# A change to a kernel

A Trainium2 kernel in Tile. Each change is traced through the code before it is run; then its result is given, and at the end why.

## The inputs

From the reference program:

~~~python
kernel_name = 'mk_decoder_preln_d4_seqx_r8_8dcc5b'
~~~

The reference program's inputs, by name, type and shape:

~~~text
x: float32 [4, 512, 128]
ctx_1024: float32 [4, 77, 128]
mask_BxS2_bk0: bool [4, 77]
L0_attn_W_attn: float32 [128, 384]
L0_attn_b_attn: float32 [384]
L0_attn_W_proj: float32 [128, 128]
L0_attn_b_proj: float32 [128]
L0_attn_temperature: float32 [1]
L0_xattn_Wk: float32 [128, 128]
L0_xattn_Wv: float32 [128, 128]
L0_xattn_bv: float32 [128]
L0_xattn_Wq: float32 [128, 128]
L0_xattn_bq: float32 [128]
L0_xattn_Wo: float32 [128, 128]
L0_xattn_bo: float32 [128]
L0_ffn_gate_w: float32 [16, 128]
L0_ffn_gate_bias: float32 [16]
L0_ffn_Wg: float32 [16, 64, 128]
L0_ffn_Wu: float32 [16, 64, 128]
L0_ffn_Wd: float32 [16, 128, 64]
L0_ffn_Ws_g: float32 [128, 128]
L0_ffn_Ws_u: float32 [128, 128]
L0_ffn_Ws_d: float32 [128, 128]
L1_attn_wq: float32 [128, 128]
L1_attn_wk: float32 [128, 128]
L1_attn_wv: float32 [128, 128]
L1_attn_wo: float32 [128, 128]
L1_attn_bo: float32 [128]
L1_xattn_w_sim: float32 [384]
L1_xattn_b_sim: float32 [1]
L1_xattn_W_qv: float32 [512, 128]
L1_xattn_b_qv: float32 [128]
L1_ffn_router_w: float32 [64, 128]
L1_ffn_e_bias: float32 [64]
L1_ffn_gate_w: float32 [64, 128, 64]
L1_ffn_up_w: float32 [64, 128, 64]
L1_ffn_down_w: float32 [64, 64, 128]
L1_ffn_sh_gate_w: float32 [128, 256]
L1_ffn_sh_up_w: float32 [128, 256]
L1_ffn_sh_down_w: float32 [256, 128]
L2_attn_W: float32 [128, 384]
L2_xattn_rms_scale: float32 [128]
L2_xattn_q_w: float32 [4, 128, 32]
L2_xattn_kv_w: float32 [2, 1, 128, 32]
L2_xattn_out_w: float32 [4, 32, 128]
L2_ffn_Wq: float32 [16, 128, 64]
L2_ffn_Wk: float32 [16, 128, 64]
L2_ffn_Wv: float32 [16, 8, 128, 64]
L2_ffn_Wo: float32 [16, 8, 64, 128]
L2_ffn_Wsel_v: float32 [16, 8, 128]
L2_ffn_Wsel_o: float32 [16, 8, 128]
L2_ffn_ln1_g: float32 [128]
L2_ffn_ln1_b: float32 [128]
L2_ffn_ln2_g: float32 [128]
L2_ffn_ln2_b: float32 [128]
L2_ffn_W1: float32 [128, 512]
L2_ffn_b1: float32 [512]
L2_ffn_W2: float32 [512, 128]
L2_ffn_b2: float32 [128]
L3_attn_Wq: float32 [128, 128]
L3_attn_Wk: float32 [128, 128]
L3_attn_Wv: float32 [128, 128]
L3_xattn_w_q: float32 [128, 1024]
L3_xattn_w_k: float32 [128, 1024]
L3_xattn_w_v: float32 [128, 1024]
L3_xattn_w_o: float32 [1024, 128]
L3_ffn_gate_w: bfloat16 [32, 128]
L3_ffn_bias: float32 [32]
L3_ffn_W1: bfloat16 [32, 128, 64]
L3_ffn_W3: bfloat16 [32, 128, 64]
L3_ffn_W2: bfloat16 [32, 64, 128]
L3_ffn_sw1: bfloat16 [64, 128]
L3_ffn_sw3: bfloat16 [64, 128]
L3_ffn_sw2: bfloat16 [128, 64]
~~~

## The kernel

This version passes the check below. Parts that the changes do not touch are left out, as marked.

~~~python
import math
from contextlib import ExitStack
import ml_dtypes
import numpy as np
import concourse.bacc as bacc
import concourse.bass as bass
import concourse.tile as tile
from concourse import bass_isa, mybir
from concourse.bass_utils import run_bass_kernel_spmd
from concourse.masks import make_identity
F32 = mybir.dt.float32
BF16 = mybir.dt.bfloat16
# ... lines 13 to 17 left out
PSUM = bass.MemoryType.PSUM
P = 128
B, S, D = 4, 512, 128
NT = B * S // P
TB = S // P
L = 77
# ... lines 24 to 29 left out
class Pack:
    def __init__(self):
        self.parts, self.at, self.n = [], {}, 0
    def add(self, name, a):
        a = np.asarray(a)
        a = a.reshape(a.shape[0], -1)
        self.at[name] = (a.shape[0], self.n, a.shape[1])
        self.parts.append(a)
        self.n += a.shape[1]
    def array(self):
        out = np.zeros((P, self.n), self.parts[0].dtype)
        for (rows, at, cols), a in zip(self.at.values(), self.parts):
            out[:rows, at : at + cols] = a
        return out
def col(v):
    return np.asarray(v).reshape(-1, 1)
def row(v):
    return np.asarray(v).reshape(1, -1)
def rep(v):
    v = np.asarray(v).reshape(1, -1)
# ... lines 50 to 52 left out
def pairs_out(w):
    w = np.asarray(w)
    e, i, d = w.shape
    return w.reshape(e // 2, 2 * i, d).transpose(1, 0, 2)
def expert_packs(packs, stage, wg, wu, wd, sg, su, sd):
    n, i = wd.shape[1], sg.shape[1]
    units = [(f"s{c // P}", sg[:, c : c + P], su[:, c : c + P], sd[c : c + P]) for c in range(0, i, P)]
    units += [(f"{u}", wg.reshape(P, n, P)[:, u], wu.reshape(P, n, P)[:, u], wd[:, u]) for u in range(n)]
    parts = -(-len(units) // UNITS)
    for k in range(parts):
        p = packs[f"{stage}.{k}"] = Pack()
# ... lines 64 to 71 left out
def in_parts(a, n):
    out = []
    for _ in range(n):
# ... lines 75 to 77 left out
def position_rows():
# ... lines 79 to 84 left out
        for j, at in enumerate(in_parts(pos, 2)):
# ... lines 86 to 89 left out
    return q.reshape(24, 16 * S), k.reshape(27, 4 * S)
def pack_all(inp):
    f32 = np.float32
    packs = {}
    p = packs["const"] = Pack()
# ... lines 95 to 98 left out
    p.add("fill", -np.concatenate(parts).astype(f32).reshape(3, 1))
# ... lines 100 to 105 left out
    p.add("ctxT", ctx.reshape(B * L, D).T)
# ... lines 107 to 110 left out
    one, zero = np.ones((32, S), f32), np.zeros((32, S), f32)
    p.add("cos", np.tile(np.concatenate([c, c, one]), (2, 1)))
    p.add("sin", np.tile(np.concatenate([-s, s, zero]), (2, 1)))
    p = packs["l0_attn.qk"] = Pack()
# ... lines 115 to 120 left out
    p.add("temp", np.broadcast_to(inp["L0_attn_temperature"].reshape(1, 1), (P, 1)))
    p = packs["l0_attn.vo"] = Pack()
    wp = np.zeros((4, 4, 32, D), f32)
    wp[:, :, :8] = inp["L0_attn_W_proj"].reshape(4, 4, 8, D)
    p.add("wp", wp.reshape(4, P, D).transpose(1, 0, 2))
    bv = np.zeros((4, 4, 32), f32)
    bv[:, :, :8] = bias[256:].reshape(4, 4, 8)
    p.add("bv", bv.reshape(4, P).T)
    p.add("bp", row(inp["L0_attn_b_proj"]))
    p = packs["s1"] = Pack()
    for n in ("Wk", "Wv", "Wq", "Wo"):
        p.add(n, inp["L0_xattn_" + n].T)
# ... lines 133 to 135 left out
    p.add("gate", inp["L0_ffn_gate_w"].T)
    p.add("gate_bias", rep(inp["L0_ffn_gate_bias"]))
    expert_packs(
        packs, "l0_ffn",
        pairs_in(inp["L0_ffn_Wg"].transpose(0, 2, 1)), pairs_in(inp["L0_ffn_Wu"].transpose(0, 2, 1)),
        pairs_out(inp["L0_ffn_Wd"].transpose(0, 2, 1)),
        inp["L0_ffn_Ws_g"].T, inp["L0_ffn_Ws_u"].T, inp["L0_ffn_Ws_d"].T,
    )
    p = packs["s2"] = Pack()
    p.add("wq", inp["L1_attn_wq"].T)
    p.add("wk", inp["L1_attn_wk"].T)
    p.add("wv", inp["L1_attn_wv"].T)
    p.add("wo", inp["L1_attn_wo"].T)
    p.add("bo", rep(inp["L1_attn_bo"]))
    p.add("w", inp["L1_xattn_w_sim"].reshape(3, D).T)
    p.add("b", inp["L1_xattn_b_sim"].reshape(1, 1))
    p.add("W", inp["L1_xattn_W_qv"].reshape(4, D, D).transpose(1, 0, 2))
    p.add("bqv", rep(inp["L1_xattn_b_qv"]))
    p.add("gate", inp["L1_ffn_router_w"].T)
    p.add("gate_bias", rep(inp["L1_ffn_e_bias"]))
    expert_packs(
        packs, "l1_ffn",
# ... lines 158 to 160 left out
    p = packs["s3"] = Pack()
    p.add("w", inp["L2_attn_W"])
    turn = np.concatenate([np.arange(16, 32), np.arange(16)])
# ... lines 164 to 166 left out
    p.add("qr", qw[..., turn])
    p.add("k", np.tile(kw, (1, 4)))
    p.add("kr", np.tile(kw[:, turn], (1, 4)))
    p.add("v", np.tile(vw, (1, 4)))
    p.add("o", inp["L2_xattn_out_w"].reshape(P, D))
# ... lines 172 to 181 left out
    for hp in range(8):
        h = slice(2 * hp, 2 * hp + 2)
        p = packs[f"l2_ffn.qkv{hp}"] = Pack()
        for n, key in (("q", "L2_ffn_Wq"), ("k", "L2_ffn_Wk")):
            p.add(n, inp[key][h].transpose(1, 0, 2))
        p.add("v", inp["L2_ffn_Wv"][h].transpose(2, 0, 1, 3))
        p = packs[f"l2_ffn.o{hp}"] = Pack()
        p.add("o", inp["L2_ffn_Wo"][h].transpose(0, 2, 1, 3).reshape(P, 8, D))
    p = packs["s4"] = Pack()
    p.add("W1", inp["L2_ffn_W1"])
    p.add("W2", inp["L2_ffn_W2"].reshape(4, P, D).transpose(1, 0, 2))
    p.add("b1", inp["L2_ffn_b1"].reshape(4, P).T)
    p.add("b2", col(inp["L2_ffn_b2"]))
    p.add("g1", col(inp["L2_ffn_ln1_g"]))
    p.add("c1", col(inp["L2_ffn_ln1_b"]))
    p.add("g2", rep(inp["L2_ffn_ln2_g"]))
# ... lines 198 to 208 stand in the diff
    p.add("gate", inp["L3_ffn_gate_w"].T)
    expert_packs(
        packs, "l3_ffn",
        pairs_in(inp["L3_ffn_W1"]), pairs_in(inp["L3_ffn_W3"]), pairs_out(inp["L3_ffn_W2"]),
        inp["L3_ffn_sw1"].T, inp["L3_ffn_sw3"].T, inp["L3_ffn_sw2"].T,
    )
    return packs
class Weights:
    def __init__(self, t, at):
        self.t, self.at = t, at
    def __getitem__(self, name):
        rows, at, cols = self.at[name]
        return self.t[:rows, at : at + cols]
class Net:
    SLOTS, SLOT = 4, 1280
    def __init__(self, ctx, tc, packs, dram, feed):
        self.tc, self.nc = tc, tc.nc
        self.packs, self.dram = packs, dram
        self.feed, self.loaded = feed, []
        self.stay = {}
        self.turn = 0
        self.puts = []
        self.last = []
        self.chunks, self.sums = {}, {}
# ... lines 233 to 237 left out
        self.away = pool("away", 1, space=bass.MemoryType.DRAM)
# ... lines 239 to 245 left out
        self.want(0)
        self.const = self.load("const", k, "const")
        self.want(1)
# ... lines 249 to 260 left out
        nc.gpsimd.affine_select(
            out=self.causal, in_=self.causal, pattern=[[-1, P]], compare_op=ALU.is_ge,
            fill=-BIG, base=0, channel_multiplier=1,
        )
    def pool(self, name, bufs=1, right=False):
# ... lines 266 to 268 left out
    def banks(self, ctx, **tags):
        assert sum(tags.values()) <= 8
        self.ps = ctx.enter_context(self.tc.tile_pool(name="ps", bufs=1, space=PSUM, reuse_waits="tile"))
        self.tags = tags
    def bank(self, tag, shape, dt=F32):
        tag = tag if tag in self.tags else "mm"
        return self.ps.tile(list(shape), dt, tag=tag, name=tag, bufs=self.tags[tag])
    def mm(self, shape=(P, 512)):
        return self.bank("mm", shape)
    def sm(self, shape=(P, 512)):
        return self.bank("s", shape)
    def acc(self, shape=(P, 512)):
        return self.bank("acc", shape)
    def load(self, name, pool, tag, cols=None, dt=F32):
        at, n = self.packs[name]
        src = self.dram[name]
        t = pool.tile([P, cols or n], dt, tag=tag, name="w_" + name.replace(".", "_"))
        cast = src.dtype != dt
        (self.nc.gpsimd if cast else self.nc.sync).dma_start(t[:, :n], src)
        return Weights(t, at)
# ... lines 289 to 292 left out
    def want(self, i):
        while len(self.loaded) <= min(i, len(self.feed) - 1):
            self.loaded.append(self.load(self.feed[len(self.loaded)], self.wpool, "w", self.SLOT))
    def pack(self, i, name):
        if name in self.stay:
            return self.stay[name]
        assert self.feed[i] == name, (self.feed[i], name)
        self.want(i)
        return self.loaded[i]
    def weave(self, dense, chain=(), every=1.0, lead=0, ahead=0):
        chain, due, urgent = iter(chain), -lead, True
        for _ in dense:
            due += 1
            while due >= every:
                with self.tc.high_priority(offset=ahead) if ahead and urgent else ExitStack():
                    urgent = next(chain, None) != "later"
                due -= every
        for _ in chain:
            pass
# ... lines 312 to 319 left out
    def lagged(self, items, *phases):
        for r in range(len(items) + max(lag for _, lag in phases)):
            for phase, lag in phases:
                if 0 <= r - lag < len(items):
                    phase(*items[r - lag])
                    yield
    def dot(self, out, *pairs):
        for i, (lhsT, rhs) in enumerate(pairs):
            self.nc.tensor.matmul(out, lhsT=lhsT, rhs=rhs, start=i == 0, stop=i == len(pairs) - 1)
    def move(self, out, in_):
        self.turn ^= 1
        if self.turn:
            self.nc.vector.tensor_copy(out, in_)
        else:
            self.nc.scalar.copy(out, in_)
    def tt(self, out, a, b, op):
        self.nc.vector.tensor_tensor(out, a, b, op)
    def tokens(self, b):
        return self.xT[:, b * S : (b + 1) * S]
    def tile_of(self, t):
        return self.xT[:, t * P : (t + 1) * P]
# ... lines 341 to 382 left out
    def norm(self, b, rms=False):
        nc = self.nc
        mv = self.moments(lambda j: self.x[:, TB * b + j, :], TB, self.small, "ln")
        yield
        rstd = self.small.tile([P, TB], F32, tag="rstd", name="rstd")
        self.rsqrt(rstd, mv[:, :, 1], 1e-5)
        if rms:
            r, s = (self.small.tile([P, TB], F32, tag="rms", name="rms") for _ in range(2))
            self.tt(r, rstd, rstd, ALU.mult)
            self.tt(r, r, mv[:, :, 1], ALU.mult)
            self.rsqrt(s, r, 1e-6)
            self.tt(rstd, rstd, s, ALU.mult)
        yield
        nmr = self.small.tile([P, TB], F32, tag="nmr", name="nmr")
        self.scaled_rows(self.rows_of(self.xn, b), self.rows_of(self.x, b), mv, rstd, nmr)
        yield
        t = self.sm((P, TB, P))
        for j in range(TB):
            nc.tensor.transpose(t[:, j, :], self.xn[:, TB * b + j, :], self.ident)
        nc.scalar.copy(self.tokens(b), t.rearrange("p j t -> p (j t)"))
        yield
    def less_maxima(self, ps, n, pool, bufs, m=None):
# ... lines 405 to 417 left out
    def keys_first4(self, ins, pool, bufs):
# ... lines 419 to 423 left out
        nc.scalar.copy(eT, t[:L].rearrange("l j q -> l (j q)"))
# ... lines 425 to 428 left out
    def top2(self, v, pool, tag, bufs=1):
# ... lines 430 to 445 left out
    def router(self, group, W, E, pool, m):
        nc = self.nc
        n = TB * len(group)
        one = lambda shape, name: pool.tile(shape, F32, tag=name, name=name, bufs=1)
        ps = self.sm((P, n, E))
        for t in range(n):
            self.dot(ps[:, t, :], (self.tile_of(TB * group[0] + t), W["gate"]))
# ... lines 453 to 458 left out
    def allowed_groups(self, sb, G, TG, pool):
        nc = self.nc
        T, E = sb.shape[1], sb.shape[2]
        n = E // G
        one = lambda shape, name: pool.tile(shape, F32, tag=name, name=name, bufs=1)
# ... lines 464 to 466 left out
        gs = one([P, T, G], "gs")
        self.tt(gs.unsqueeze(3), hi, lo, ALU.add)
        other = gs.unsqueeze(2).to_broadcast([P, T, G, G])
        own = gs.unsqueeze(3).to_broadcast([P, T, G, G])
        gt, eq = one([P, T, G, G], "ggt"), one([P, T, G, G], "geq")
# ... lines 472 to 474 left out
        tri = self.const[f"tri{G}"].unsqueeze(1).to_broadcast([P, T, G * G])
# ... lines 476 to 478 left out
        rank = one([P, T, G], "rank")
# ... lines 480 to 483 left out
        self.tt(v, v, rank.unsqueeze(3).to_broadcast([P, T, G, n]), ALU.add)
        yield
    def topk(self, sb, E, k, pool, m):
        nc = self.nc
        T = sb.shape[1]
        one = lambda shape, name: pool.tile(shape, F32, tag=name, name=name, bufs=1)
        m8, hit = one([P, T, 8], "m8"), one([P, T, E + 8], "hit")
        for t in range(T):
# ... lines 492 to 495 left out
        for t in range(T):
            nc.vector.match_replace(hit[:, t, :], m8[:, t, :], sb[:, t, :], -PAD)
        yield
        m["hit"] = one([P, T, E], "chosen")
        nc.vector.tensor_scalar(m["hit"], hit[:, :, :E], -PAD, None, ALU.is_equal)
    def scaled(self, w, pool, floor=None, eps=0.0, scale=1.0):
        nc = self.nc
        T, E = w.shape[1], w.shape[2]
        s = pool.tile([P, T], F32, tag="wsum", name="wsum", bufs=1)
# ... lines 505 to 512 left out
        self.tt(w, w, s.unsqueeze(2).to_broadcast([P, T, E]), ALU.mult)
    def spread(self, w, group, away, pool):
        nc = self.nc
        T, E = w.shape[1], w.shape[2]
        wp = pool.tile([P, T, E], F32, name="w_halves", tag="w_halves", bufs=1)
# ... lines 518 to 521 left out
        for i, b in enumerate(group):
# ... lines 523 to 527 left out
            nc.sync.dma_start(away[b], wT)
# ... lines 529 to 542 left out
    def capped(self, b, W, pool, m):
        nc = self.nc
        E = 32
        one = lambda shape, name: pool.tile(shape, F32, tag=name, name=name, bufs=1)
# ... lines 547 to 553 left out
        before = one([P, TB, E], "before")
# ... lines 555 to 564 left out
        for t in range(TB):
            self.dot(pp[:, t, :], (self.const["upper"], hit[:, t, :]), (self.ones, before[:, t, :]))
# ... lines 567 to 569 left out
    def tokens_in_three(self, b, pool):
        nc = self.nc
        self.x3 = x3 = pool.tile([P, 3, S], BF16, name="x3", bufs=1)
        rest = pool.tile([P, S], F32, name="x_rest", bufs=1)
        nc.scalar.copy(x3[:, 0], self.tokens(b))
        self.tt(rest, self.tokens(b), x3[:, 0], ALU.subtract)
        yield
        nc.scalar.copy(x3[:, 1], rest)
        self.tt(x3[:, 2], rest, x3[:, 1], ALU.subtract)
        yield
    def route_dense(self, b, W, pool):
# ... lines 581 to 591 left out
        t = self.bank("s", [3 * E, S], BF16)
# ... lines 593 to 595 left out
        nc.scalar.copy(self.w3T, t)
        yield
    def route_slots(self, b, W, pool):
# ... lines 599 to 601 left out
        one = lambda shape, name: pool.tile(shape, F32, tag=name, name=name, bufs=1)
# ... lines 603 to 605 left out
        nc.vector.scalar_tensor_tensor(
            code, m["place"], float(E), self.const["slot1"].unsqueeze(1).to_broadcast([P, TB, E]), ALU.mult, ALU.add
# ... lines 608 to 627 left out
        same = one([P, TB, K, E], "same")
# ... lines 629 to 640 left out
        for _ in range(min(n, len(self.puts))):
# ... lines 642 to 647 left out
    def empty_slots(self, pool):
        E, K, R = 32, 4, D + 2
        self.gap = pool.tile([P, 8], F32, name="gap", bufs=1)
        self.slots = self.away.tile([E * CAP, R], F32, name="slots")
        self.back = self.away.tile([3 * S * K, D], F32, name="back")
        rows = pool.tile([3 * E, E], F32, name="own_rows", bufs=1)
        self.pick3 = pool.tile([3 * E, E, 64], BF16, name="pick3", bufs=1)
        at = lambda i: self.ident[: 3 * E, i * E : i * E + E]
        self.nc.gpsimd.tensor_tensor(rows, at(0), at(1), ALU.add)
        self.nc.gpsimd.tensor_tensor(rows, rows, at(2), ALU.add)
        yield
        self.nc.scalar.copy(self.pick3, rows.unsqueeze(2).to_broadcast([3 * E, E, 64]))
        yield
        none = pool.tile([P, 8, R], F32, name="none_rows", bufs=1)
        zero = none[:, :, :D]
        self.nc.gpsimd.memset(none, 0.0)
        nowhere = none[:, :, D + 1]
        self.nc.vector.tensor_scalar(nowhere.bitcast(I32), nowhere, float(1 << 20), None, ALU.add)
        rows = self.slots.rearrange("(g p n) d -> g p n d", p=P, n=8)
        for g in range(4):
            self.nc.sync.dma_start(rows[g], none)
        rows = self.back.rearrange("(g p n) d -> g p n d", p=P, n=8)
        for g in range(6):
            self.nc.sync.dma_start(rows[g], zero)
        yield
    def slot_experts(self, base, pool):
        nc = self.nc
        H = D // 2
        units = {}
        for i, (name, _, routed) in enumerate(self.units_of("l3_ffn", None)):
# ... lines 678 to 683 left out
        def turn(q):
# ... lines 685 to 714 left out
            y = pool.tile([P, 2, 2, D], F32, tag="made", name="made", bufs=6)
# ... lines 716 to 737 left out
        yield from self.lagged([(q,) for q in range(8)], (turn, 0), (inner_turn, 1), (inner, 0), (down, 1))
    def shared_rows(self, b, W, pool):
        nc = self.nc
        H = D // 2
# ... lines 742 to 777 left out
        at = []
# ... lines 779 to 782 left out
    def ffn(self, stage, group, E, base, pool):
        nc = self.nc
        packs = self.units_of(stage, group)
        blocks = [packs[i : i + 2] for i in range(0, len(packs), 2)]
        away = self.chunks[stage]
# ... lines 788 to 805 left out
        at = base
        for k, blk in enumerate(blocks):
            Ws = [self.pack(at + i, n) for i, (n, _, _) in enumerate(blk)]
            at += len(blk)
            ahead = at + len(blocks[k + 1]) - 1 if k + 1 < len(blocks) else at + 1
# ... lines 811 to 844 left out
    def dense_rows(self, b, pool, ahead=5):
        nc = self.nc
        y = self.sums["l3_ffn", b] = pool.tile([P, S], F32, name="y", bufs=1)
# ... lines 848 to 883 left out
    def l0_attn(self, pool, W, Wo):
        nc, tc = self.nc, self.tc
        one = lambda shape, name, dt=F32: pool.tile(shape, dt, name=name, bufs=1)
# ... lines 887 to 914 left out
        items = [(b, g) for b in range(B) for g in range(4)]
        made, ys, stacks = {}, {}, {}
        def project(b):
            xb = self.tokens(b)
            pq, pk = self.mm(), self.mm()
            self.dot(pq, (W["wq"], xb))
            self.dot(pk, (W["wk"], xb))
            q, k = (pool.tile([P, S], F32, tag=n, name=n, bufs=1) for n in "qk")
# ... lines 923 to 937 left out
            kd = [self.away.tile([16, 24, S], BF16, name=f"k_parts{b}_{c}") for c in range(3)]
# ... lines 939 to 949 left out
        def load(b, g):
            qd, kd = stacks[b]
            for c in range(3):
                r = slice(24 * c, 24 * c + 24)
                nc.sync.dma_start(qs[g][r], qd[4 * g : 4 * g + 4].rearrange("h r t -> r h t"))
                nc.sync.dma_start(ks[g][r], kd[c][4 * g : 4 * g + 4].rearrange("h r t -> r h t"))
# ... lines 956 to 1011 left out
        def values(b, g):
# ... lines 1013 to 1036 left out
        def rounds(first, last):
# ... lines 1038 to 1045 left out
            for r in range(first, last):
# ... lines 1047 to 1052 left out
                ahead = project(now[0] + 1) if now and now[1] == 1 and now[0] + 1 < B else iter(())
# ... lines 1054 to 1097 left out
    def l0_xattn(self, b, W, pool):
# ... lines 1099 to 1102 left out
        pq = self.sm()
# ... lines 1104 to 1134 left out
    def l1_attn(self, b, W, pool):
# ... lines 1136 to 1140 left out
        pq, pk = self.sm(), self.sm((P, TB, D))
# ... lines 1142 to 1162 left out
        for j0 in range(0, TB, 2):
# ... lines 1164 to 1190 left out
        nc.vector.tensor_scalar(r, self.const["ctxT"], w[:, 2:3], w[:, 0:1], ALU.mult, ALU.add)
# ... lines 1192 to 1250 left out
    def l2_attn(self, b, W, pool, n):
# ... lines 1252 to 1258 left out
        pq = self.sm()
# ... lines 1260 to 1262 left out
        pk = self.sm()
# ... lines 1264 to 1288 left out
        yield from self.norm(b, rms=True)
    def l2_context(self, W, pool, work):
        nc = self.nc
        H = 4
        one = lambda shape, name: pool.tile(shape, F32, tag=name, name=name, bufs=1)
# ... lines 1294 to 1323 left out
        kb, vo = one([P, B, H, L], "kb"), one([L, H, B, D], "vo")
# ... lines 1325 to 1347 left out
    def l2_xattn(self, b, W, pool, n):
        nc = self.nc
        H = 4
        kb, vo, fill = self.x2
# ... lines 1352 to 1368 left out
        for j0 in range(0, TB, 2):
# ... lines 1370 to 1391 left out
    def keep_two(self, s, pool, n):
        nc = self.nc
        r = s.shape[1]
        _, lo = self.top2(s, pool, "k2", n)
# ... lines 1396 to 1417 left out
    def l2_gates(self, b, W, gv, away, pool, n):
        nc = self.nc
        H, E = 16, 8
# ... lines 1421 to 1436 left out
    def l2_ffn(self, pool, gv, y, away, passes, feed, wants, late):
# ... lines 1438 to 1440 left out
        sums = [pool.tile([P, 32], F32, name=f"sums{i}") for i in range(2)]
# ... lines 1442 to 1446 left out
        made = {}
        def project(t):
            if t == n:
                return []
            b, hp = passes[t]
# ... lines 1452 to 1454 left out
            def rope():
                qk = pool.tile([P, 2, S], F32, tag="qk", name="qk")
                r = pool.tile([P, 2, S], F32, tag="roped", name="roped", bufs=2)
                ps = [self.mm(), self.mm()]
                for i, w in enumerate("qk"):
                    self.dot(ps[i], (W[w], self.tokens(b)))
                nc.scalar.mul(qk[:, 0], ps[0], 0.125)
                nc.scalar.copy(qk[:, 1], ps[1])
                for i, scale in enumerate((0.125, 1.0)):
                    nc.vector.scalar_tensor_tensor(r[:, i], ps[i], scale, self.const["cos"], ALU.mult, ALU.mult)
                for to in (0, 16, 64, 80):
                    at = to ^ 16
                    nc.sync.dma_start(other[to : to + 16], qk[at : at + 16])
                made[t]["q"], made[t]["k"] = r[:, 0], r[:, 1]
                made[t]["r"] = r
            def rope_rest():
                r = made[t]["r"]
                self.tt(other, other, self.const["sin"].unsqueeze(1).to_broadcast([P, 2, S]), ALU.mult)
                self.tt(r, r, other, ALU.add)
            gx = {}
            def value(j, hl):
                if hl == 0:
                    gx[j] = pool.tile([P, 2, E, 64], F32, tag="gvx", name="gvx", bufs=2)
                pv = self.mm((P, E, 64))
                self.dot(
                    pv.rearrange("p e i -> p (e i)"),
                    (self.tile_of(TB * b + j), W["v"][:, hl * 512 : hl * 512 + 512]),
                )
                at = (2 * hp + hl) * E
# ... lines 1484 to 1490 left out
            steps = [lambda j=j, hl=hl: value(j, hl) for j in range(TB) for hl in range(2)]
            return [rope] + steps[:4] + [rope_rest] + steps[4:]
        def attend(t):
            b, hp = passes[t]
            m = made[t]
# ... lines 1496 to 1498 left out
            def spread(part):
                c = m["c", part] = pool.tile([P, 2, S], F32, tag="c", name="c", bufs=4)
                for hl in range(2):
                    at = (2 * hp + hl) * E + 2 * part
                    src = away[b, at : at + 2].rearrange("e s -> (e s)")
# ... lines 1504 to 1507 left out
            def score(*at):
                for i in at:
                    ss = [self.mm() for _ in range(2)]
                    for hl in range(2):
                        r = slice(64 * hl, 64 * hl + 64)
                        self.dot(ss[hl], (m["q"][r, i * P : i * P + P], m["k"][r, :]))
                    es[i] = [self.exps(ss[hl], den[:, TB * hl + i : TB * hl + i + 1], pool, 6) for hl in range(2)]
            def turn(i):
                for hl in range(2):
                    p = self.mm((P, TB, P))
                    for j in range(TB):
                        nc.tensor.transpose(p[:, j, :], es[i][hl][:, j * P : j * P + P], self.ident)
                    nc.scalar.copy(eT[hl][:, :, i * P : i * P + P], p)
# ... lines 1521 to 1534 left out
            def values():
                spread(1)
                po = self.mm()
# ... lines 1538 to 1543 left out
                self.tt(po, po, m.pop("d"), ALU.mult)
                m["o"] = po
            return [
                (lambda: score(0, 1), 4), (lambda: turn(0), 1), (lambda: score(2, 3), 1), (lambda: turn(1), 2),
                (invert, 0), (lambda: turn(2), 2), (lambda: turn(3), 2), (spread_sums, 1), (values, 4),
            ]
        def finish(t):
            if t < 0:
                return []
            b, hp = passes[t]
            m, W = made.pop(t), self.pack(feed[t][1], f"l2_ffn.o{hp}")
            acc = self.mm()
            hs = {}
            def expert(e):
# ... lines 1558 to 1562 left out
                if e > 0:
                    nc.tensor.matmul(
                        acc, lhsT=W["o"][:, (e - 1) * D : e * D], rhs=hs.pop(e - 1), start=e == 1, stop=e == E
                    )
                if e == E:
                    if hp == 0:
                        nc.scalar.copy(y[b], acc)
# ... lines 1570 to 1572 left out
        def rounds(first, last):
# ... lines 1574 to 1577 left out
            for t in range(first, last):
                if t in wants:
                    self.want(wants[t])
                done, new = finish(t - 1), project(min(t + 1, n))
                if t in late:
                    fill = done + [lambda: self.want(late[t])] + new
# ... lines 1584 to 1595 left out
    def merged(self, *lists):
        at = [((i + 0.5) / len(steps), n, step) for n, steps in enumerate(lists) for i, step in enumerate(steps)]
        return [step for _, _, step in sorted(at, key=lambda a: a[:2])]
    def emit(self, main, fill):
        total, done, passed = sum(w for _, w in main), 0, 0
# ... lines 1601 to 1609 left out
    def l2_dense(self, b, yT, W, pool):
# ... lines 1611 to 1628 left out
        py = self.sm()
# ... lines 1630 to 1635 left out
        nc.scalar.copy(z, self.turned(yT))
# ... lines 1637 to 1642 left out
        yield from self.norm(b)
# ... lines 1644 to 1651 left out
    def l3_attn(self, W, pool, gv, y):
        nc = self.nc
        one = lambda shape, name: pool.tile(shape, F32, name=name)
        q, k = one([P, 3, S], "q"), one([P, 3, S], "k")
        v = [self.rows_of(gv, b) for b in range(B)]
        at = [0, 512, 896, 1152, 1280]
# ... lines 1658 to 1662 left out
        nc.gpsimd.affine_select(
            out=below, in_=later, pattern=[[-1, P]], compare_op=ALU.is_gt, fill=0.0, base=0, channel_multiplier=1,
        )
        def project(b):
            xb = self.tokens(b)
            to = b % 3
            ps = self.mm()
            self.dot(ps, (W["Wq"], xb))
            nc.scalar.mul(q[:, to], ps, 1.0 / math.sqrt(D))
            yield
            ps = self.mm((P, 4, D))
            for c in range(4):
                self.dot(ps[:, c, :], (xb[:, c::4], W["Wk"]))
            by = nc.vector.tensor_copy if b == 3 else nc.scalar.copy
            by(k[:, to], ps.rearrange("p c d -> p (c d)"))
            yield
        def value(b):
            ps = self.mm((P, TB, D))
            for j in range(TB):
                self.dot(ps[:, j, :], (self.tile_of(TB * b + j), W["Wv"]))
            nc.scalar.copy(v[b], ps)
# ... lines 1684 to 1688 left out
        def masked(b, tails):
            ps = self.mm((P, TB, D))
# ... lines 1691 to 1694 left out
        def score(b, j):
            s = self.mm()[:, : wide[j]]
            self.dot(s, (k[:, b % 3, j * P : j * P + P], q[:, b % 3, j * P :]))
            return s
        def three():
            for j in range(TB):
                c, w, m = slice(at[j], at[j + 1]), wide[j], lse[j]
                over = lambda a: a.unsqueeze(1).to_broadcast([P, 2, w])
                for b in range(3):
                    nc.scalar.copy(e[:, b, c], score(b, j))
# ... lines 1705 to 1724 left out
            for j in range(TB):
                c, w = slice(at[j], at[j + 1]), wide[j]
# ... lines 1727 to 1731 left out
                nc.gpsimd.affine_select(
                    out=p, in_=p, pattern=[[0, 3], [1, P]], compare_op=ALU.is_ge, fill=0.0, base=0, channel_multiplier=-1,
                )
                p = lse[j][:, :P]
                nc.gpsimd.affine_select(
                    out=p, in_=p, pattern=[[1, P]], compare_op=ALU.is_ge, fill=1e4, base=0, channel_multiplier=-1,
                )
                yield
        def attended(b, p):
            ps = self.mm((P, TB, D))
# ... lines 1742 to 1744 left out
        def pairs(a, by_row):
            ts = [self.mm((P, 2, P)) for _ in range(2)]
# ... lines 1747 to 1754 left out
        def scaled(out, a, r, m):
            for j in range(2):
                for i, by in ((j, nc.scalar), (2 + j, nc.vector)):
                    c = slice(i, i + 1)
# ... lines 1759 to 1762 left out
        def tokens_of(b):
            rows, to = self.rows_of(self.xn, b), self.tokens(b)
            ts = pairs(rows, False)
            nc.scalar.copy(to[:, : S // 2], ts[0].rearrange("p j t -> p (j t)"))
            nc.vector.tensor_copy(to[:, S // 2 :], ts[1].rearrange("p j t -> p (j t)"))
        def last(b, D_, keys, pool):
# ... lines 1769 to 1773 left out
            t = self.mm((P, TB, P))
# ... lines 1775 to 1793 left out
            self.add_rows(0, kept.pop())
            for f in range(4):
                ph = self.mm()
# ... lines 1797 to 1803 left out
            py = self.mm()
# ... lines 1805 to 1808 left out
            ps = self.mm()
            for _ in range(4):
# ... lines 1811 to 1826 left out
            xb = self.tokens(b)
            pk, pq = self.mm((P, 4, D)), self.mm()
            for i in range(4):
                self.dot(pk[:, i, :], (xb[:, i::4], W["Wk"]))
            self.dot(pq, (W["Wq"], xb))
            nc.vector.tensor_copy(k[:, b % 3], pk.rearrange("p c d -> p (c d)"))
            nc.scalar.mul(q[:, b % 3], pq, 1.0 / math.sqrt(D))
# ... lines 1834 to 1839 left out
            cols = [slice(at[j], at[j + 1]) for j in range(TB)]
# ... lines 1841 to 1852 left out
            rest_of = slice(at[1], at[-1])
            nc.gpsimd.tensor_tensor(e[:, 2, rest_of], e[:, 2, rest_of], rest[:, rest_of], ALU.mult)
            self.add_rows(0, ps)
            pb, p1, p2 = attended(b, part), attended(1, e[:, 1]), attended(2, e[:, 2])
            scaled(
                self.rows_of(self.xn, 0), self.rows_of(self.x, 0),
                *factors(self.moments(lambda j: self.x[:, j, :], TB, self.small, "nr"))
            )
            self.add_rows(b, ps3)
            self.add_rows(b, pb)
            tokens_of(0)
            self.add_rows(1, p1)
            self.add_rows(2, p2)
            return self.xn[:, TB - 1, :1]
# ... lines 1867 to 1889 stand in the diff
                po = self.bank("f", (P, B, D))
                r = slice(64 * h, 64 * h + 64)
                for b in range(B):
                    self.dot(po[:L, b, :], (vT[r, b * L : b * L + L], Wo["o"][r, c]))
                nc.scalar.copy(vo[:, h], po[:L])
            nc.sync.dma_start(vd[2 * hp * L : 2 * (hp + 1) * L].rearrange("(h l) b d -> l h b d", l=L), vo)
# ... lines 1896 to 1936 stand in the diff
                made[b, "e"] = pool.tile([P, TB, 16, L], F32, tag="heads", name="heads", bufs=2)
            for i, s in enumerate(es):
                s = s.rearrange("p (j h) l -> p j h l", j=2)
                e = made[b, "e"][:, 2 * i : 2 * i + 2, 2 * hp : 2 * hp + 2, :]
                m, r = (pool.tile([P, 2, 2], F32, tag=t, name=t, bufs=8) for t in ("sm_m", "sm_s"))
                wide = lambda a: a.unsqueeze(3).to_broadcast([P, 2, 2, L])
                nc.vector.tensor_reduce(m, s, AX.X, ALU.max)
                self.tt(e, s, wide(m), ALU.subtract)
                nc.scalar.activation(e, e, AF.Exp)
                nc.vector.tensor_reduce(r, e, AX.X, ALU.add)
                nc.vector.reciprocal(r, r)
                nc.gpsimd.tensor_tensor(e, e, wide(r), ALU.mult)
                if (b, hp) not in items[-2:]:
                    self.put(2 if i and b == B - 1 else 1)
        def turn(b, hp):
            e = made[b, "e"].rearrange("p j h l -> p j (h l)")
            for i in blocks[hp]:
                r0, r1 = rows[i]
                t = self.mm((P, TB, P))
                for j in range(TB):
                    nc.tensor.transpose(t[: r1 - r0, j, :], e[:, j, r0:r1], self.ident)
                eT = pool.tile([P, S], F32, tag="eT", name="eT", bufs=4)
                nc.scalar.copy(eT[: r1 - r0], t[: r1 - r0].rearrange("l j q -> l (j q)"))
                made[b, i] = eT
        def values(b, hp):
            if hp == 0:
                accs[b] = self.acc()
            for i in blocks[hp]:
                n = rows[i][1] - rows[i][0]
                nc.tensor.matmul(
                    accs[b], lhsT=vo[:n, i, b, :], rhs=made.pop((b, i))[:n], start=i == 0, stop=i == len(rows) - 1,
                )
# ... lines 1969 to 1975 stand in the diff
def chained(*chains):
    for c in chains:
        yield from c
def some(steps, n):
    for _ in range(n):
        if next(steps, steps) is steps:
            return
        yield
def build(nc, packs, dram):
    first, second = GROUPS
    of = lambda stage: [n for n in packs if n.startswith(stage + ".") and n[-1].isdigit()]
    f2 = [f"l2_ffn.{kind}{hp}" for hp in range(8) for kind in ("qkv", "o")]
    feed = ["l0_attn.qk", "l0_attn.vo"]
    by_pass = [f"l2_ffn.qkv{i % 8}" for i in range(16)], [f"l2_ffn.o{i % 8}" for i in range(16)]
    one_by_one = [by_pass[0][0]]
    for i in range(15):
        one_by_one += [by_pass[0][i + 1], by_pass[1][i]]
    one_by_one.append(by_pass[1][15])
# ... lines 1994 to 2000 stand in the diff
    with tile.TileContext(nc) as tc, ExitStack() as ctx:
        net = Net(ctx, tc, packs, dram, feed)
        both = lambda group, chain: net.turns(*[chain(b) for b in group])
        pools = {}
        def open_pool(name, right=False):
            pools[name] = ExitStack()
            return pools[name].enter_context(net.pool(name, right=right))
        close_pool = lambda name: pools.pop(name).close()
        def banks(**tags):
            if "banks" in pools:
# ... lines 2011 to 2015 left out
        banks(mm=7, s=1)
        for _ in net.norm(0):
            pass
        rounds = net.l0_attn(a0, *[net.pack(i, feed[i]) for i in range(2)])
        w1 = net.load("s1", s1, "w")
        net.weave(rounds(0, 7), chained(net.norm(1), net.norm(2), net.norm(3), net.l0_context(s1, w1)), 4)
        net.want(at["l0a"] + 1)
# ... lines 2023 to 2025 left out
        net.weave(rounds(7, 11), net.l0_xattn(0, w1, s1), 2.5)
        net.weave(rounds(11, 19), chained(net.l0_xattn(1, w1, s1), net.route("l0_ffn", first, w1, s1)), 2.5)
# ... lines 2028 to 2030 left out
        net.weave(net.ffn("l0_ffn", first, 16, at["l0a"], ff), chain1(second), 0.41)
        close_pool("s1")
        s2 = open_pool("s2", right=True)
        w2 = net.load("s2", s2, "w")
        def chain2(group):
            yield from both(group, lambda b: chained(net.l1_attn(b, w2, s2), net.l1_xattn(b, w2, s2)))
            yield from net.route("l1_ffn", group, w2, s2)
        x3c = open_pool("x3c")
        net.weave(
            net.turns(net.ffn("l0_ffn", second, 16, at["l0b"], ff), net.l3_context(x3c)),
            chained(net.l1_context(s2, w2), chain2(first)), 0.48, 3,
        )
        close_pool("x3c")
        net.weave(net.ffn("l1_ffn", first, 64, at["l1a"], ff), chain2(second), 0.97, 3)
# ... lines 2045 to 2048 left out
        away = net.away.tile([B, 128, S], F32, name="gates")
        s3 = open_pool("s3", right=True)
        w3 = net.load("s3", s3, "w")
        def chain3(b, pool, n):
            yield from net.l2_attn(b, w3, pool, n)
            yield from net.l2_xattn(b, w3, pool, n)
            yield from net.l2_gates(b, w3, gv, away, pool, n)
        work = open_pool("s3w", right=True)
        net.weave(
            net.ffn("l1_ffn", second, 64, at["l1b"], ff),
            chained(net.l2_context(w3, s3, work), both(first, lambda b: chain3(b, work, 2))), 0.48, 3,
        )
        net.flush()
        for b in second:
            net.add_columns(b, net.sums.pop(("l1_ffn", b)))
        close_pool("ff")
        close_pool("s3w")
        f2 = open_pool("f2")
        work = open_pool("s3w", right=True)
        banks(mm=7, s=1)
        passes = [(b, hp) for hp in range(8) for b in first]
        passes += [(b, hp) for b in second for hp in range(8)]
        l2, split = at["l2"], at["l2"] + 16
        where = [(l2 + 2 * hp, l2 + 2 * hp + 1) for _, hp in passes[:16]]
        where += [(split + max(2 * i - 1, 0), split + min(2 * i + 2, 31)) for i in range(16)]
        wants = {t: where[t][0] + 2 for t in range(0, 16, 2)}
        wants.update({15: split + 1, 16: split + 2})
        wants.update({t: split + min(2 * (t - 16) + 3, 31) for t in range(17, 32)})
        rounds = net.l2_ffn(f2, gv, y, away, passes, where, wants, {16: split + 3})
        net.weave(rounds(0, 15), chained(*[chain3(b, work, 1) for b in second]), 3.3)
        close_pool("s3w")
        close_pool("s3")
        s4 = open_pool("s4", right=True)
        w4 = net.load("s4", s4, "w")
        dense = lambda b: net.l2_dense(b, y[b], w4, s4)
        a3 = open_pool("a3", right=True)
        project, three, last = net.l3_attn(w4, a3, gv, y)
# ... lines 2086 to 2092 stand in the diff
            last(3, w4, lambda: net.l3_keys(x3c), a3b)
        close_pool("a3b")
        close_pool("a3")
        close_pool("s4")
        close_pool("gates")
        s5 = open_pool("s5", right=True)
# ... lines 2099 to 2105 stand in the diff
        def onto_x3(b):
            net.add_columns(b, net.sums.pop(("l3_xattn", b)))
            yield
            yield from net.norm(b)
# ... lines 2110 to 2121 stand in the diff
        net.add_columns(3, net.sums.pop(("l3_xattn", 3)))
        close_pool("x3")
        close_pool("x3c")
        ff = open_pool("ff3")
        banks(f=4, acc=1, s=3)
        net.want(at["l3"] + 2)
        net.in_bf16 = {n: net.load(n, ff, f"b{i}", dt=BF16) for i, n in enumerate(of("l3_ffn"))}
        for i, n in enumerate(of("l3_ffn")):
            net.stay[n] = net.loaded[at["l3"] + i] if i < 3 else net.widened(net.in_bf16[n], ff, f"w{i}")
        shared = [net.shared_rows(b, net.stay[of("l3_ffn")[0]], ff) for b in range(3)]
        chain = chained(net.norm(3), net.tokens_in_three(3, ff), net.route_dense(3, W5, s5))
        dense = net.dense_rows(3, ff)
        net.weave(chained(*shared, some(dense, 5)), chain, 0.3)
        with tc.manual_schedule(engines={mybir.EngineType.Pool}):
            net.weave(net.slot_experts(at["l3"], ff), some(dense, 9), 3, 4)
        with tc.manual_schedule(engines={mybir.EngineType.DVE}):
            back = net.returned(range(3), ff)
            next(back)
            for _ in dense:
                pass
            for _ in chained(net.out(3), back):
# ... lines 2143 to 2145 left out
def kernel(**inputs):
    inp = {k: np.asarray(v) for k, v in inputs.items()}
    packs = pack_all(inp)
    arrays = {n: p.array() for n, p in packs.items()}
    arrays["x"] = np.ascontiguousarray(inp["x"].reshape(B * S, D))
    arrays["l0_q"], arrays["l0_k"] = position_rows()
    arrays["mask"] = np.ascontiguousarray(
        np.broadcast_to(inp["mask_BxS2_bk0"].reshape(1, B * L), (P, B * L))
    )
    nc = bacc.Bacc("TRN2", target_bir_lowering=False, num_devices=1)
    dram = {
        n: nc.dram_tensor(f"in_{n}".replace(".", "_"), a.shape, mybir.dt.from_np(a.dtype), kind="ExternalInput").ap()
        for n, a in arrays.items()
    }
    dram["out"] = nc.dram_tensor("out", (B * S, D), F32, kind="ExternalOutput").ap()
    build(nc, {n: (p.at, p.n) for n, p in packs.items()}, dram)
    r = run_bass_kernel_spmd(nc, [{f"in_{n}".replace(".", "_"): a for n, a in arrays.items()}], core_ids=[0])
    return r.results[0]["out"].reshape(B, S, D)
~~~

## The check

Each version is built for the chip and then run in the instruction-level simulator with its race detector on. The run must end, and the outputs must be finite and agree with the reference within bounds. A version can fail by a data race, a semaphore race, a deadlock, NaN or inf, wrong values, a read of memory that it has not written, or a refusal by the build. The simulator fills memory that was never written with NaN and refuses most reads of bytes that still belong to an earlier tile. Tile gives a tile its slot at its first write; tiles of one tag take their slots in the order in which the code first writes them, while other ready work may be reordered; a deadlock over slots is found when the kernel is built.

## Change 1, to the kernel above

~~~diff
--- before.py
+++ after.py
@@ -198,11 +198,13 @@
     p.add("c2", rep(inp["L2_ffn_ln2_b"]))
     for n in ("Wq", "Wk", "Wv"):
         p.add(n, inp["L3_attn_" + n].T)
-    for n in "kvq":
+    for n, w in (
+        ("k", inp["L3_xattn_w_k"].T), ("q", inp["L3_xattn_w_q"].T), ("o", inp["L3_xattn_w_o"]),
+    ):
         packs[f"l3_xattn.{n}"] = Pack()
-        packs[f"l3_xattn.{n}"].add(n, inp["L3_xattn_w_" + n])
-    packs["l3_xattn.o"] = Pack()
-    packs["l3_xattn.o"].add("o", inp["L3_xattn_w_o"].reshape(8, P, D).transpose(1, 0, 2))
+        packs[f"l3_xattn.{n}"].add(n, w.reshape(8, P, D).transpose(1, 0, 2))
+    packs["l3_xattn.v"] = Pack()
+    packs["l3_xattn.v"].add("v", inp["L3_xattn_w_v"])
     p = packs["s5"] = Pack()
     p.add("gate_bias", rep(inp["L3_ffn_bias"]))
     p = packs["s5.gate"] = Pack()
@@ -1867,23 +1869,31 @@
         return project, three, last
     def l3_context(self, pool):
         nc = self.nc
-        Wk, Wv, Wo = (self.load("l3_xattn." + n, pool, "x3" + n) for n in "kvo")
-        kd = self.away.tile([2, 64, 8, B, L], F32, name="x3_k")
+        Wk, Wq, Wv, Wo = (self.load("l3_xattn." + n, pool, "x3" + n) for n in "kqvo")
+        kd = self.away.tile([B, P, 8, 2, L], F32, name="x3_k")
         vd = self.away.tile([16 * L, B, D], F32, name="x3_vo")
         self.x3 = kd, vd
         yield
         for hp in range(8):
             c = slice(hp * P, hp * P + P)
-            pk = self.bank("f", (P, B, L))
-            self.dot(pk.rearrange("p b l -> p (b l)"), (Wk["k"][:, c], self.const["ctxT"]))
-            k = pool.tile([P, B, L], F32, tag="x3kT", name="x3kT", bufs=2)
-            nc.scalar.copy(k, pk)
+            pa = self.bank("f", (P, 2, D))
             for h in range(2):
-                nc.sync.dma_start(kd[h, :, hp], k[64 * h : 64 * h + 64])
+                r = slice(64 * h, 64 * h + 64)
+                self.dot(pa[:, h, :], (Wk["k"][r, c], Wq["q"][r, c]))
+            qk = pool.tile([P, 2, D], F32, tag="x3qk", name="x3qk", bufs=2)
+            nc.scalar.mul(qk, pa, 0.125)
             pv = self.bank("f", (P, B * L))
             self.dot(pv, (Wv["v"][:, c], self.const["ctxT"]))
             vT = pool.tile([P, B * L], F32, tag="x3vT", name="x3vT", bufs=2)
             nc.scalar.copy(vT, pv)
+            yield
+            k = pool.tile([P, B, 2, L], F32, tag="x3kx", name="x3kx", bufs=2)
+            for h in range(2):
+                pk = self.bank("f", (P, B, L))
+                self.dot(pk.rearrange("p b l -> p (b l)"), (qk[:, h, :], self.const["ctxT"]))
+                nc.scalar.copy(k[:, :, h, :], pk)
+            for b in range(B):
+                nc.sync.dma_start(kd[b, :, hp], k[:, b])
             yield
             vo = pool.tile([L, 2, B, D], F32, tag="x3vo", name="x3vo", bufs=2)
             for h in range(2):
@@ -1896,41 +1906,31 @@
             yield
     def l3_keys(self, pool):
         kd, vd = self.x3
-        kb = pool.tile([P, 8, B, 2, L], F32, name="kb")
+        kb = pool.tile([P, B, 8, 2, L], F32, name="kb")
         n, rest = 16 * L // P, 16 * L % P
         vo = pool.tile([P, n + 1, B, D], F32, name="vo")
-        self.nc.gpsimd.memset(kb, 0.0)
-        for h in range(2):
-            self.nc.sync.dma_start(kb[64 * h : 64 * h + 64, :, :, h, :], kd[h])
+        for b in range(B):
+            self.nc.sync.dma_start(kb[:, b], kd[b])
         self.nc.sync.dma_start(vo[:, :n], vd[: n * P].rearrange("(r p) b d -> p r b d", p=P))
         self.nc.sync.dma_start(vo[:rest, n], vd[n * P :])
         self.x3 = kb, vo
-    def l3_xattn(self, base, pool):
+    def l3_xattn(self, pool):
         nc, tc = self.nc, self.tc
         HP = 8
-        Wq = self.pack(base, "l3_xattn.q")
         kb, vo = self.x3
         items = [(b, hp) for b in range(B) for hp in range(HP)]
         made = {}
         accs = {}
         rows = [(r, min(r + P, 16 * L)) for r in range(0, 16 * L, P)]
         blocks = [[i for i, (_, r) in enumerate(rows) if (r - 1) // (2 * L) == hp] for hp in range(HP)]
-        def projections(b, hp):
-            c = slice(hp * P, hp * P + P)
-            pq = self.mm()
-            self.dot(pq, (Wq["q"][:, c], self.tokens(b)))
-            q = pool.tile([P, S], F32, tag="q", name="q", bufs=3)
-            nc.scalar.mul(q, pq, 0.125)
-            made[b, hp, "q"] = q
         def scores(b, hp):
-            q = made.pop((b, hp, "q"))
             es = []
             for j0 in range(0, TB, 2):
                 s = self.mm((P, 4, L))
                 for j in range(2):
                     self.dot(
                         s[:, 2 * j : 2 * j + 2, :].rearrange("p h l -> p (h l)"),
-                        (q[:, (j0 + j) * P : (j0 + j + 1) * P], kb[:, hp, b].rearrange("p h l -> p (h l)")),
+                        (self.tile_of(TB * b + j0 + j), kb[:, b, hp].rearrange("p h l -> p (h l)")),
                     )
                 es.append(s)
             if hp == 0:
@@ -1969,7 +1969,7 @@
             if hp == HP - 1:
                 self.sums["l3_xattn", b] = pool.tile([P, S], F32, tag="yT", name="yT", bufs=2)
                 nc.scalar.copy(self.sums["l3_xattn", b], accs[b])
-        return self.lagged(items, (projections, 0), (scores, 1), (values, 4), (turn, 3))
+        return self.lagged(items, (scores, 0), (values, 3), (turn, 2))
     def out(self, b):
         yield from self.ffn_onto_x("l3_ffn", b)
         self.store(b)
@@ -1994,7 +1994,7 @@
     at = {}
     for name, part in (
         ("l0a", of("l0_ffn")), ("l0b", of("l0_ffn")), ("l1a", of("l1_ffn")), ("l1b", of("l1_ffn")),
-        ("l2", f2 + one_by_one), ("x3", ["l3_xattn.q"]), ("l3", of("l3_ffn")[:3]),
+        ("l2", f2 + one_by_one), ("l3", of("l3_ffn")[:3]),
     ):
         at[name] = len(feed)
         feed += part
@@ -2086,7 +2086,6 @@
         net.weave(rounds(15, 25), chained(dense(0), dense(1), project(0), project(1)), 4.5, 30)
         net.weave(rounds(25, 33), chained(dense(2), project(2), three()), 2.6)
         close_pool("f2")
-        net.want(at["x3"])
         x3c, a3b = open_pool("x3c"), open_pool("a3b")
         E = mybir.EngineType
         with tc.manual_schedule(engines={E.PE, E.DVE, E.Activation, E.Pool}):
@@ -2099,7 +2098,7 @@
         x3 = open_pool("x3")
         banks(mm=5, acc=2, s=1)
         w5 = net.load("s5", s5, "w")
-        steps = net.l3_xattn(at["x3"], x3)
+        steps = net.l3_xattn(x3)
         class Both(dict):
             def __missing__(self, name):
                 return (w5.gate if name == "gate" else w5)[name]
@@ -2110,12 +2109,12 @@
         W5 = Both()
         chain5 = lambda b: chained(onto_x3(b), net.route_slots(b, W5, s5))
         with tc.manual_schedule(engines={mybir.EngineType.Pool}):
-            net.weave(some(steps, 40), chained(net.norm(1), net.empty_slots(s5), net.norm(2), net.norm(3)), 2.5)
+            net.weave(some(steps, 28), chained(net.norm(1), net.empty_slots(s5), net.norm(2), net.norm(3)), 1.75)
             w5.gate = net.load("s5.gate", s5, "wg")
-            net.weave(some(steps, 32), chain5(0), 1.3, ahead=300)
+            net.weave(some(steps, 24), chain5(0), 0.97, ahead=300)
             net.want(at["l3"] + 1)
-            net.weave(some(steps, 32), chain5(1), 1.3, ahead=300)
-            net.weave(steps, chain5(2), 0.85, ahead=300)
+            net.weave(some(steps, 24), chain5(1), 0.97, ahead=300)
+            net.weave(steps, chain5(2), 0.71, ahead=300)
             while net.puts:
                 net.put(1)
                 net.pause()
~~~

### Trace

1. The diff, hunk by hunk.
- Hunk 1: packs `l3_xattn.k`, `.q` and `.o` become `w.reshape(8, P, D).transpose(1, 0, 2)`, with k and q transposed first. The v pack is unchanged.
- Hunk 2, `l3_context`: loads a fourth pack, `Wq`. `kd` becomes `[B, P, 8, 2, L]`. New PSUM tile `pa` of shape `(P, 2, D)`, tag "f", written by two matmuls on rows `r`. New SBUF tags `x3qk` and `x3kx`. `pk` is now taken per head. Four stores per `hp`, one more `yield`.
- Hunk 3: `kb` becomes `[P, B, 8, 2, L]`, the `memset` goes, four loads fill it. `projections` goes. `scores` uses `self.tile_of(TB * b + j0 + j)` as `lhsT`.
- Hunk 4: lags become scores 0, values 3, turn 2.
- Hunks 5 to 7: `l3_xattn.q` leaves `feed`, `net.want(at["x3"])` goes, the call loses `base`.
- Hunk 8: step counts 28, 24, 24 and new weave ratios.

2. Packs. Before, `Wq["q"][:, c]` with `c` up to 1024 was `lhsT`, so `w_q` and `w_k` are `[128, 1024]`. The transpose is `[1024, 128]`; reshaped and permuted it is `[128, 8, 128]`: partition = channel within pair `hp`, columns `hp*128 + d`. `Pack.add` flattens it to 1024 columns. The o pack gets the same expression as before.

3. Arithmetic. Old score for head h: 0.125 · Σ_ch (Σ_e x[e,t] Wq[e,ch]) (Σ_d Wk[d,ch] ctx[d,l]) over 64 channels. New: `self.dot(pa[:, h, :], (Wk["k"][r, c], Wq["q"][r, c]))` gives pa[d, h, e] = Σ_ch Wk[d,ch] Wq[e,ch]. `qk = 0.125 · pa`. `pk = qk[:, h, :].T @ ctxT` gives [e, (b l)]. The score is `tile_of(...)`ᵀ[t, e] times `kb[e, (h l)]`. The two forms agree, up to fp32 rounding order.

4. The two writers of `pa`. `self.bank("f", (P, 2, D))` is one tile of 256 fp32 columns, 1024 bytes per partition, padded to one 2 KiB bank. If "f" is not among the tags it falls back to "mm", still one tile.
- hp = 0, h = 0: `r = 0:64`, `c = 0:128`. Both operands start at partition 0, K = 64, M = 128. Output is columns 0 to 127 on all 128 partitions.
- hp = 0, h = 1: `r = 64:128`. Both operands start at partition 64. Output is columns 128 to 255, same bank, all four quadrants.
- hp = 7: the same with `c = 896:1024`.

The Trainium skill, "TensorE: Matmul & The Clock Gate", states that the row of the tile position follows the operands' start partition, and that matmuls in distinct row groups run concurrently, a few nanoseconds apart. So h = 0 is row tile 0 and h = 1 is row tile 64.

5. Do the written-bits spoil the data? Each `dot` holds one pair, so `start=True, stop=True`. The second start clears the bank's bits but not the first head's data, and nothing accumulates afterwards. Values survive this point.

6. Is anything placed between the two matmuls? The loop `for h in range(2)` issues them back to back. The second reads nothing the first writes, and the output columns are disjoint. Tile gives two TensorE instructions queue order only, which does not keep different row tiles of one tiling mode out of one bank. The Trainium skill, "PSUM — Partial Sum Buffer", states that different row tiles may not access one bank at the same time, that software must synchronise them, that disjoint addresses in one bank and quadrant still collide, and that such writes raised the collision error at four or more fp32 columns per matmul. Here each writes 128 columns. The first reader, `nc.scalar.mul(qk, pa, 0.125)`, waits for both but separates neither from the other.

7. Comparison with the printed row-tiled code. In `l3_context`, `po = self.bank("f", (P, B, D))` stands inside `for h in range(2)`, so each row tile owns a bank; its four `b` matmuls share one `r`. In `l2_ffn`, `ss = [self.mm() for _ in range(2)]` gives each `hl` its own tile. `pa` is the one printed tile taken outside the `h` loop and written from rows 0 and 64. The bank conflict arises at hp = 0 and on each of the eight trips.

8. `pk` and `k`. `pk` is 4·77 = 308 columns, under 512, taken anew per head, with K = 128 from partition 0. `nc.scalar.copy(k[:, :, h, :], pk)` writes both halves of `k` before `kd[b, :, hp]` is stored from `k[:, b]`, shape `[P, 2, 77]`. Over hp = 0 to 7 and b = 0 to 3 every element of `kd` is written.

9. The removed `memset`. `kb[:, b]` is `[P, 8, 2, L]` and `kd[b]` is `[P, 8, 2, L]`, so four loads cover all of `kb`. The zeros masked the other head's channels; the new form contracts over all 128 features and needs none. The size stays 8·4·2·77·4 = 19712 bytes.

10. Slots. Each "f" tile has its reader traced before the next `yield`. `qk` lives across one `yield` with `bufs=2`, and is read in the same trip. No slot is held against a later first write here. The first `x3c` pool grows by 4096 for `Wq`, 2·1024 for `qk` and 2·(2464 − 1232) for `k`, about 8.4 KiB. The total cannot be formed, since the other pools are left out.

11. Lags. Turn trails scores by 2 and values trails turn by 1, as before (1, 3, 4). For hp = 0, `blocks[0] = [0]` since (128 − 1)//154 = 0; those lines are untouched. The yields fall from four to three per round, and 40, 32, 32 become 28, 24, 24.

12. When does `scores` read `xT`? The old first reader was `projections` at lag 0, so item (b, 0) still reads at round 8b. With ratio 1.75, the four yields of `norm(1)` are traced by step 7, and `scores(1, 0)` comes at about step 9 (eight lone score yields at rounds 0 and 1 and two to three per round after make it later still, near step 20). `empty_slots` has 3 yields, so `norm(2)` ends at chain step 11 and `norm(3)` at 15, dense step 27; `weave` drains the rest. `chain5(0)` begins after 28 steps: rounds 0 and 1 give 1 yield each, round 2 gives 2, rounds 3 to 10 give 24, in total 28. Round 10 runs `values` of item 7, which sets `sums["l3_xattn", 0]`. The count fits exactly, and 24 more reach round 18 for b = 1. `norm(0)` then rewrites `tokens(0)` after the last `scores(0, 7)` of round 7.

13. Feed. Dropping one entry shifts `at["l3"]` by one, and `want` loads in list order. The weight pool's slot handling is left out.

14. Weighing. Arithmetic, coverage of `kd` and `kb`, and step counts close. Space cannot be summed and remains a possible build refusal. The fault the printed lines show is step 6: two row tiles write one bank of `pa` with nothing between them, first at hp = 0 of `l3_context`. The forecast is a PSUM bank conflict reported as a data race.

Verdict before the run: it fails with a data race (chance of passing: 14 in 100).

### Result

The version failed with a data race.

~~~text
PsumBankConflict: PSUM bank conflict (core 0): PE WRITE(f_3713) and the earlier PE WRITE(f_3713) both use PSUM bank 0, partitions 0-31, and nothing orders them: the earlier instruction is PE instruction #2401 and engine PE is only synchronized with PE instructions through #2386. PSUM collision: two Tensor Engine matmuls from different row tiles (stationary operands at SBUF partitions 0 and 64, tiling mode 64x128) write the same PSUM bank quadrant (partitions 0-127 and 0-127) without ordering. The PE array runs different row tiles of one tiling mode concurrently; on trn2 this is NRT error 1004 (PSUM_COLLISION) at 4 or more fp32 columns per matmul and silently wrong sums at 1-2 columns.
Prior Instruction I-3714 :  PE Matmult wait:S[Activation_49]>=309 out=[dt.float32@f_3713_set:[[256, 128], [1, 128]]] in=[dt.float32@w_l3_xattn_q_3692_set:[[1024, 64], [1, 128]], dt.float32@w_l3_xattn_k_3690_set:[[1024, 64], [1, 128]]] start_tensor_calc=True stop_tensor_calc=True tile_size=(64, 128) tile_position=(0, 0) 
Current Instruction I-3715 :  PE Matmult out=[dt.float32@f_3713_set+128:[[256, 128], [1, 128]]] in=[dt.float32@w_l3_xattn_q_3692_set+65536:[[1024, 64], [1, 128]], dt.float32@w_l3_xattn_k_3690_set+65536:[[1024, 64], [1, 128]]] start_tensor_calc=True stop_tensor_calc=True tile_size=(64, 128) tile_position=(64, 0)  update:S[PE_49]+=2
~~~

## Trying a fix

Step 6 found this fault: in the message, I-3714 and I-3715 are the `h` = 0 and `h` = 1 matmuls of `pa`. Both write `f_3713`, the second at +128, from row tiles (0, 0) and (64, 0), with nothing ordering them.

~~~diff
--- before.py
+++ after.py
@@ -1877,10 +1877,10 @@
         for hp in range(8):
             c = slice(hp * P, hp * P + P)
-            pa = self.bank("f", (P, 2, D))
+            qk = pool.tile([P, 2, D], F32, tag="x3qk", name="x3qk", bufs=2)
             for h in range(2):
                 r = slice(64 * h, 64 * h + 64)
-                self.dot(pa[:, h, :], (Wk["k"][r, c], Wq["q"][r, c]))
-            qk = pool.tile([P, 2, D], F32, tag="x3qk", name="x3qk", bufs=2)
-            nc.scalar.mul(qk, pa, 0.125)
+                pa = self.bank("f", (P, D))
+                self.dot(pa, (Wk["k"][r, c], Wq["q"][r, c]))
+                nc.scalar.mul(qk[:, h, :], pa, 0.125)
             pv = self.bank("f", (P, B * L))
             self.dot(pv, (Wv["v"][:, c], self.const["ctxT"]))
~~~

Each row tile now writes its own PSUM tile, and a reused bank waits for the `nc.scalar.mul` that reads the earlier one. Both halves of `qk` are written before `pk` reads them. The patch asks for one more "f" tile per trip, but each is read before the next is taken, so a slot deadlock is unlikely. SBUF size is unchanged and the run got past the build. A later fault hidden by the first stays possible. Chance of passing: 80 in 100.

The patched version passed the check.

The run confirms that the version passes in the simulator once `pa` is taken inside the `h` loop; it was not run on a chip. The patch cures the fault: each row tile writes a PSUM tile of its own. It gives up the single `nc.scalar.mul` over both heads for one per head, and no part of the change. The printed lines show no other place to mend.

## Why change 1 failed

The rule stands in the message and in the Trainium skill, "PSUM — Partial Sum Buffer": different row tiles of one tiling mode may not write one bank quadrant at once, even at disjoint columns, and queue order does not keep them apart. Both predict error 1004 on trn2 at this width, so a chip would be harmed too (not run). The older row-tiled code in `l3_context` was safe because `po` is taken inside the `h` loop.

The trace in hindsight. Step 6 decided it, on the row positions of step 4. Step 12 is false in "`scores(1, 0)` comes at about step 9": rounds 0 to 7 yield 1 + 1 + 2 + 5 × 3 = 19, so it is step 20, and the step's own "near step 20" is right. Its "eight lone score yields at rounds 0 and 1" are two. The space doubt of steps 10 and 14 is settled: the build succeeded, and the patched version has the same SBUF tiles and passes. Step 12 assumed that `onto_x3` reaches `tokens(0)` only through `norm`; `add_columns` is left out. Step 13 rested on left-out slot handling.

To carry over. Where a change adds matmuls of one tiling mode whose operands start in different row tiles (here at partitions 0 and 64), check that each row tile writes a PSUM tile of its own, or that a wait or an explicit drain orders the writes that share a bank quadrant; disjoint columns of one bank do not keep them apart.
